# A change to a kernel

A Trainium2 kernel in Tile. Each change is traced through the code before it is run; then its result is given, and at the end why.

## The inputs

From the reference program:

~~~python
kernel_name = 'mk_gnn_resnorm_d2_gnn_r32_e14e48'
~~~

The reference program's inputs, by name, type and shape:

~~~text
x: float32 [3125, 64]
src: int32 [100000]
dst: int32 [100000]
edge_attr_3: float32 [100000, 3]
edge_weight1: float32 [100000, 1]
L0_gnn_Wi: float32 [128, 64]
L0_gnn_bi: float32 [128]
L0_gnn_Wq: float32 [4, 128, 128]
L0_gnn_bq: float32 [4, 128]
L0_gnn_Wk: float32 [4, 128, 128]
L0_gnn_bk: float32 [4, 128]
L0_gnn_Wv: float32 [4, 128, 128]
L0_gnn_bv: float32 [4, 128]
L0_gnn_Ws: float32 [4, 128, 128]
L0_gnn_bs: float32 [4, 128]
L0_gnn_Wbeta: float32 [4, 1, 384]
L0_gnn_ln_g: float32 [4, 128]
L0_gnn_ln_b: float32 [4, 128]
L0_gnn_W1: float32 [4, 512, 128]
L0_gnn_b1: float32 [4, 512]
L0_gnn_W2: float32 [4, 128, 512]
L0_gnn_b2: float32 [4, 128]
L0_gnn_Wo: float32 [64, 128]
L0_gnn_bo: float32 [64]
L1_gnn_mw1: float32 [144, 128]
L1_gnn_mb1: float32 [128]
L1_gnn_mw2: float32 [128, 64]
L1_gnn_mb2: float32 [64]
L1_gnn_uw1: float32 [128, 64]
L1_gnn_ub1: float32 [64]
L1_gnn_uw2: float32 [64, 64]
L1_gnn_ub2: float32 [64]
L1_gnn_ln_g: float32 [64]
L1_gnn_ln_b: float32 [64]
~~~

## The kernel

This version passes the check below. Parts that the changes do not touch are left out, as marked.

~~~python
from contextlib import ExitStack
import concourse.bass as bass
import concourse.tile as tile
from concourse import mybir
from concourse.masks import make_identity
from concourse._compat import with_exitstack
F32 = mybir.dt.float32
BF16 = mybir.dt.bfloat16
I32 = mybir.dt.int32
AF = mybir.ActivationFunctionType
ALU = mybir.AluOpType
AX = mybir.AxisListType
# ... lines 13 to 15 left out
P = 128
N = 3125
NT = (N + P - 1) // P
NP = NT * P
E = 100000
EP = 125
EC = E // EP
IC = 2
IS = IC * P
NR = (E + IS - 1) // IS
SR = 4
ER = (NR + SR - 1) // SR * SR * IC
NI = NR + NT - 1
GC = 4
GS = GC * P
HEADS = 8
DH = 16
DX = DH + 1
HID = 128
IB = 16
BC = IB * IC
GB = BC // GC
NBAT = (NI + IB - 1) // IB
NIT = NBAT * IB
NCH = NIT * IC
NG = NCH // GC
NC = (NCH + P - 1) // P
NCP = NC * P
DT = 4
SPB = 16
CI = 164
CC = CI * IC
# ... lines 48 to 52 left out
ORDER = [i * IC + c for c in range(IC) for i in range(GC // IC)]
GH = GC // IC * HEADS
LAG = GB + 6
IN_TILE = "tile numbers are clamped to the node tiles when they are computed"
def bcast(ap, dims):
    return bass.AP(tensor=ap.tensor, offset=ap.offset, ap=dims)
class Consts:
    def __init__(self, nc, pool):
        self.ident = pool.tile([P, P], F32, name="ident")
        make_identity(nc, self.ident)
        self.iota = pool.tile([P, P], F32, name="iota")
        nc.gpsimd.iota(self.iota, pattern=[[1, P]], base=0, channel_multiplier=0,
                       allow_small_or_imprecise_dtypes=True)
        self.ones = pool.tile([P, P], F32, name="ones")
        nc.vector.memset(self.ones, 1.0)
        self.part = pool.tile([P, 1], F32, name="part")
        nc.gpsimd.iota(self.part, pattern=[[0, 1]], base=0, channel_multiplier=1,
                       allow_small_or_imprecise_dtypes=True)
def counting_sort(tc, k, dst, dst_c, src_c, w_c, ed_d):
    nc = tc.nc
    with tc.tile_pool(name="sort", bufs=1) as one, tc.tile_pool(name="sortw", bufs=3) as work, \
# ... lines 74 to 102 left out
        for c in range(0, EC, 100):
            nc.vector.tensor_tensor(
                hot_hi[:, c:c + 100, :],
                k.iota[:EP, :NT].unsqueeze(1).to_broadcast([EP, 100, NT]),
                hi_f[:, c:c + 100].unsqueeze(2).to_broadcast([EP, 100, NT]), op=ALU.is_equal)
        def hot_lo(c, n):
            t = work.tile([EP, n, P], BF16, name=f"hot_lo{n}")
            nc.vector.tensor_tensor(
                t, k.iota[:EP, :].unsqueeze(1).to_broadcast([EP, n, P]),
                lo_f[:, c:c + n].unsqueeze(2).to_broadcast([EP, n, P]), op=ALU.is_equal)
# ... lines 113 to 122 left out
        nc.vector.tensor_scalar(upper, k.iota, k.part, None, op0=ALU.is_gt)
# ... lines 124 to 128 left out
        nc.vector.tensor_tensor_scan(tend, tot, tot, 0.0, op0=ALU.add, op1=ALU.bypass)
# ... lines 130 to 134 left out
        before = one.tile([EP, EP], F32, name="before")
        nc.vector.tensor_scalar(before, k.iota[:EP, :EP], k.part[:EP], None, op0=ALU.is_lt)
        run_ps = ps1.tile([P, NT], F32, name="run_ps")
        nc.tensor.matmul(run_ps, k.ident, base, start=True, stop=False, skip_group_check=True)
        run = base
        for c in range(0, EC, GC):
# ... lines 141 to 145 left out
            nc.vector.tensor_scalar(hot_t, lo_row, k.part, None, op0=ALU.is_equal)
            t = hot_lo(c, GC)
            rank = work.tile([EP, 2, GC], F32, name="rank")
            for i in range(GC):
# ... lines 150 to 152 left out
                nc.tensor.matmul(run_ps, t[:, i, :], hot_hi[:, c + i, :], start=False,
                                 stop=False, skip_group_check=True)
                run = work.tile([P, NT], F32, name="run")
                nc.scalar.copy(run, run_ps)
                same = work.tile([EP, EP], F32, name="same")
                nc.vector.scalar_tensor_tensor(
                    same, node_row[:, i * EP:(i + 1) * EP], dst_f[:, c + i:c + i + 1], before,
                    op0=ALU.is_equal, op1=ALU.mult, accum_out=rank[:, 0, i:i + 1])
                at = work.tile([EP, NT], F32, name="at")
                nc.vector.scalar_tensor_tensor(
                    at, at_ps[:EP], 1.0, hot_hi[:, c + i, :],
                    op0=ALU.mult, op1=ALU.mult, accum_out=rank[:, 1, i:i + 1])
            slot = work.tile([EP, GC], I32, name="slot")
            nc.vector.tensor_add(slot, rank[:, 0, :], rank[:, 1, :])
            for i in range(GC):
                st = nc.gpsimd.indirect_dma_start(
                    out=ed_d.rearrange("r (s j) -> (r s) j", j=3),
                    out_offset=bass.IndirectOffsetOnAxis(ap=slot[:, i:i + 1], axis=0),
                    in_=rec[:, c + i, :], in_offset=None)
                tc.declare_no_dep(st.ins, group="scatter", reason="each edge has its own place")
                tc.add_to_no_dep_group("scatter", st.ins)
def order_edges(tc, k, edges, dst, dst_c, src_c, w_c, dram):
    nc = tc.nc
    ed_d = dram.tile([ER, 3 * P], I32, name="ed_d")
    with tc.tile_pool(name="order", bufs=1) as one, \
# ... lines 178 to 183 left out
        nc.vector.tensor_reduce(downs, down, axis=AX.X, op=ALU.add)
# ... lines 185 to 195 left out
def sort_edges(tc, k, ed_d, keep, dram, keep2):
    nc = tc.nc
    tg = keep.tile([1, NCP // IC], I32, name="tg")
    src_i = keep.tile([P, NCP], I32, name="src_i")
    dloc = keep.tile([P, NCP], F32, name="dloc")
    last = keep2.tile([P, 2, NCP - C0], F32, name="last")
    window = keep2.tile([1, NCP - C0], I32, name="window")
    begins_d = dram.tile([NIT, IS + 1], BF16, name="begins_d")
    chain_d = dram.tile([NBAT, 2 * (IB + 1)], BF16, name="chain_d")
    goes_on = keep.tile([1, NBAT], F32, name="goes_on")
# ... lines 206 to 212 left out
    with tc.tile_pool(name="sort2", bufs=1) as one, tc.tile_pool(name="sort2w", bufs=2) as work, \
            tc.tile_pool(name="sort2p", bufs=2, space=PSUM) as ps, \
            tc.tile_pool(name="sort2q", bufs=1, space=PSUM) as ps1:
        H = ER // IC // SR
# ... lines 217 to 219 left out
        step = one.tile([H, SR], F32, name="step")
        nc.vector.tensor_copy(step, first)
        less = one.tile([H, SR], F32, name="less")
        nc.vector.tensor_single_scalar(less, step, float(DT), op=ALU.is_lt)
# ... lines 224 to 226 left out
        nc.vector.tensor_reduce(n_low, less_ps, axis=AX.X, op=ALU.add)
        nc.vector.tensor_scalar(n_low, n_low, -1.0, 0.0, op0=ALU.add, op1=ALU.max)
        nc.vector.tensor_scalar_add(n_low, n_low, float(DT))
        nc.vector.tensor_scalar(step, step, k.part[:H], None, op0=ALU.add)
        diag = one.tile([H, SR, H], F32, name="diag")
        for c in range(SR):
            nc.vector.tensor_scalar(diag[:, c, :], k.ident[:H, :H], step[:, c:c + 1],
                                    float(c * H), op0=ALU.add, op1=ALU.add)
            nc.vector.tensor_mul(diag[:, c, :], diag[:, c, :], k.ident[:H, :H])
# ... lines 236 to 243 left out
        nc.vector.tensor_single_scalar(part_i, chunk, IC - 1, op=ALU.bitwise_and)
        nc.vector.tensor_single_scalar(chunk, chunk, IC.bit_length() - 1,
# ... lines 246 to 250 left out
        nc.vector.tensor_scalar(item, item, n_low, None, op0=ALU.add)
# ... lines 252 to 256 left out
        for c in range(NC):
            upto = work.tile([P, SR * H], F32, name="upto", bufs=1)
            nc.vector.tensor_scalar(upto, steps, item[:, c:c + 1], None, op0=ALU.is_le,
                                    op1=ALU.add, accum_out=row[:, c:c + 1])
        nc.vector.tensor_scalar(row, row, -1.0, 0.0, op0=ALU.add, op1=ALU.max)
# ... lines 262 to 267 left out
        nc.vector.scalar_tensor_tensor(at_row, row, float(IC), part_f, op0=ALU.mult, op1=ALU.add)
        rec = one.tile([P, NC, P, 3], I32, name="rec")
        for c in range(NC):
            nc.gpsimd.indirect_dma_start(
                out=rec[:, c].rearrange("p s j -> p (s j)"), out_offset=None, in_=ed_d[:],
                in_offset=bass.IndirectOffsetOnAxis(ap=at_row[:, c:c + 1], axis=0))
        tdiag = one.tile([P, NC, P], F32, name="tdiag")
        for c in range(NC):
            nc.vector.tensor_scalar(tdiag[:, c, :], k.ident, tile_f[:, c:c + 1], None,
                                    op0=ALU.mult)
        for c in range(0, NC, GC):
# ... lines 279 to 283 left out
            nc.vector.tensor_scalar_min(tg[:, c * P // IC:(c + n) * P // IC],
                                        t_ps[:, :n * P:IC], float(NT - 1))
# ... lines 286 to 289 left out
        nc.vector.tensor_single_scalar(low_tile, tile_f, float(DT), op=ALU.is_lt)
        nc.vector.tensor_scalar_mul(tile_f, tile_f, float(P))
        nc.vector.tensor_sub(sl[:, 1], sl[:, 2], tile_f.unsqueeze(2).to_broadcast([P, NC, P]))
# ... lines 293 to 307 left out
        for c in range(NC):
            t_ps = ps.tile([P, 2, P], F32, name="t_ps")
            for j in range(2):
                nc.tensor.transpose(t_ps[:, j, :], sl[:, j, c, :], k.ident)
# ... lines 312 to 317 left out
        nc.vector.tensor_scalar(local, ins, -1000.0, 1000.0, op0=ALU.mult, op1=ALU.add)
        nc.vector.tensor_add(local, local, sl[:, 1, c0:])
        lo = one.tile([P, m], F32, name="lo")
        nc.vector.tensor_reduce(lo, local, axis=AX.X, op=ALU.min)
        nc.vector.tensor_scalar(lo, lo, float(P - DW), 0.0, op0=ALU.min, op1=ALU.max)
        nc.vector.tensor_sub(local, sl[:, 1, c0:], lo.unsqueeze(2).to_broadcast([P, m, P]))
        nc.vector.tensor_mul(ins, ins, low_tile[:, c0:].unsqueeze(2).to_broadcast([P, m, P]))
# ... lines 325 to 327 left out
        nc.vector.tensor_reduce(bad, wide.rearrange("p c s -> p (c s)"), axis=AX.X, op=ALU.max)
# ... lines 329 to 331 left out
        nc.vector.tensor_single_scalar(off, n_low, float(NIT - SPB * IB), op=ALU.is_lt)
# ... lines 333 to 335 left out
        n_bad = keep.tile([1, 1], I32, name="n_bad")
# ... lines 337 to 341 left out
        nc.vector.scalar_tensor_tensor(place[:, 0], place[:, 1], -float(P), sl[:, 0, c0:],
                                       op0=ALU.mult, op1=ALU.add)
        nc.vector.scalar_tensor_tensor(place[:, 1], place[:, 1], float(DW), local,
                                       op0=ALU.mult, op1=ALU.add)
        nc.vector.scalar_tensor_tensor(place[:, 1], place[:, 1], 1.0, ins,
                                       op0=ALU.add, op1=ALU.mult)
        nc.vector.tensor_scalar_add(place[:, 1], place[:, 1], -1.0)
        for c in range(m):
            t_ps = ps.tile([P, 2, P], F32, name="t_ps")
            for j in range(2):
                nc.tensor.transpose(t_ps[:, j, :], place[:, j, c, :], k.ident)
            nc.vector.tensor_copy(last[:, :, c * P:(c + 1) * P], t_ps)
        nc.vector.tensor_add(lo, lo, tile_f[:, c0:])
        for c in range(m):
            nc.vector.tensor_scalar(tdiag[:, c, :], k.ident, lo[:, c:c + 1], None, op0=ALU.mult)
# ... lines 357 to 359 left out
        nc.vector.tensor_scalar_min(window, w_ps[:, :m * P], float(DT * P - DW))
# ... lines 361 to 373 left out
        chain = one.tile([1, NBAT, 2, IB + 1], BF16, name="chain")
        nc.vector.memset(chain, -BIG)
        for d in range(3):
            col = one.tile([P, nb], F32, name=f"ccol{d}")
            if d < 2:
                nc.vector.tensor_reduce(col, begins[:, :, d:d + IS], axis=AX.X, op=ALU.min)
            else:
                nc.vector.tensor_copy(col, begins[:, :, 0])
            row_ps = ps.tile([1, nb, P], F32, name="crow")
            for b in range(nb):
                nc.tensor.transpose(row_ps[:, b, :], col[:, b:b + 1], k.ident)
            row = row_ps.rearrange("o n p -> o (n p)")[:, :NIT].rearrange(
                "o (n b) -> o n b", b=IB)
            if d == 0:
                nc.vector.tensor_copy(chain[:, :, 0, 1:], row)
            elif d == 1:
                nc.vector.tensor_copy(chain[:, :, 1, :IB - 1], row[:, :, :IB - 1])
            else:
                nc.vector.tensor_single_scalar(goes_on, row[:, :, 0], 0.0, op=ALU.is_equal)
        nc.sync.dma_start(chain_d.rearrange("n c -> (n c)").unsqueeze(0),
                          chain.rearrange("o n d b -> o (n d b)"))
    general = nc.values_load(n_bad[0:1, 0:1], min_val=0, max_val=P * 3)
    return dict(tg=tg, src_i=src_i, dloc=dloc, begins_d=begins_d, chain_d=chain_d,
                goes_on=goes_on, drow_d=drow_d, wrow_d=wrow_d, last=last, window=window,
# ... lines 398 to 405 stand in the diff
        self.into = [keep.tile([1, IB, HEADS], F32, name=f"into{i}") for i in range(2)]
        nc.vector.memset(self.into[1], -BIG)
# ... lines 408 to 414 stand in the diff
        nc.vector.tensor_copy(col, col_ps)
# ... lines 416 to 422 stand in the diff
                              row_ps.rearrange("o (b h) -> o b h", h=HEADS))
    def steps(self, n, alpha, ex):
        nc, work = self.tc.nc, self.work
        rows, after = self.rows[n % 2], self.rows[(n + 1) % 2]
        begins = work.tile([P, IS + 1], BF16, name="begins")
        nc.sync.dma_start(begins, bcast(self.s["begins_d"][n * IB:, :],
                                        [[IS + 1, IB], [0, HEADS], [1, IS + 1]]))
        chain = work.tile([1, 2, HEADS * (IB + 1)], BF16, name="chain")
        for d in range(2):
            nc.sync.dma_start(chain[:, d, :].rearrange("o (h b) -> o h b", h=HEADS),
# ... lines 433 to 449 stand in the diff
        nc.vector.tensor_copy(self.into[0].rearrange("o b h -> o h b"), state[:, :, :IB])
        nc.vector.tensor_copy(after[:, :, 0:1], state[:, :, IB:])
        col = yield from self.column(self.into[0])
        nc.vector.tensor_tensor_scan(fwd, begins[:, :IS], at_f, col, op0=ALU.add, op1=ALU.max)
        top = work.tile([P, IS], F32, name="top", bufs=1)
        def backward(init):
            nc.vector.tensor_tensor_scan(top[:, ::-1], begins[:, 1:][:, ::-1], fwd[:, ::-1], init,
                                         op0=ALU.add, op1=ALU.max)
        backward(-BIG)
        back = work.tile([1, HEADS, IB + 1], F32, name="back")
        nc.vector.memset(back[:, :, IB:], -BIG)
        yield from self.row(top[:, 0:1], back[:, :, :IB])
        flat = back.rearrange("o h b -> o (h b)")[:, ::-1]
        nc.vector.tensor_tensor_scan(flat, chain[:, 1, ::-1], flat, -BIG,
                                     op0=ALU.add, op1=ALU.max)
        nc.vector.tensor_copy(self.into[1][:, :IB - 1, :].rearrange("o b h -> o h b"),
                              back[:, :, 1:IB])
        col = yield from self.column(self.into[1])
        backward(col)
        nc.vector.tensor_sub(at_f, at_f, top)
        if n:
# ... lines 471 to 477 stand in the diff
        yield
        nc.scalar.activation(at_f, at_f, AF.Exp, scale=1.0 / DH ** 0.5)
# ... lines 480 to 496 stand in the diff
            nc.vector.tensor_scalar_add(self.scale, scale_ps, 1.0)
def tile_numbers(nc, tg, g, engines):
    i = g * GC // IC
    _, v = nc.values_load_multi_w_load_instructions(
        tg[0:1, i:i + TB], engines=engines, min_val=0, max_val=NT - 1,
        skip_runtime_bounds_check_because=IN_TILE)
    return v
def item_of(g, c):
    return (g * GC + c) // IC % TB
def node_rows(nc, s, g, work, bufs=2):
    row = work.tile([P, GS], BF16, name="hrow", bufs=bufs)
    nc.sync.dma_start(row, bcast(s["drow_d"][g * GC:, :], [[0, P], [1, GS]]))
    return row
def hot_rows(nc, k, row, work, bufs=2):
    hot = work.tile([P, GS], BF16, name="hrows", bufs=bufs)
    nc.vector.tensor_scalar(hot, row, k.part, None, op0=ALU.is_equal)
    return hot
def hot_cols(nc, k, s, g, work, bufs=2):
    hot = work.tile([P, GC, P], F32, name="hcols", bufs=bufs)
    nc.vector.tensor_tensor(
        hot, k.iota.unsqueeze(1).to_broadcast([P, GC, P]),
        s["dloc"][:, g * GC:(g + 1) * GC].unsqueeze(2).to_broadcast([P, GC, P]), op=ALU.is_equal)
    return hot
def parts(nc, work, x, out):
    rest = x
    for i in range(3):
        nc.scalar.copy(out[:, :, i, :], rest)
        if i < 2:
            left = work.tile([P, GC, HID], F32, name=f"left{i}")
            nc.gpsimd.tensor_sub(left[:, :x.shape[1]], rest, out[:, :, i, :])
            rest = left[:, :x.shape[1]]
def gather(nc, s, table, g, out, order=range(GC)):
    for x, c in enumerate(order):
        i = g * GC + c
        nc.gpsimd.indirect_dma_start(
            out=out[:, x, :], out_offset=None, in_=table[:],
            in_offset=bass.IndirectOffsetOnAxis(ap=s["src_i"][:, i:i + 1], axis=0))
def moments(tc, x, eps, work):
# ... lines 535 to 541 left out
    nc.scalar.activation(rstd, mv[:, :, 1], AF.Sqrt, bias=eps)
# ... lines 543 to 545 left out
    nc = tc.nc
    for t in range(t0, t1):
        nc.vector.tensor_scalar(out[:, t, :], x[:, t, :], mv[:, t, 0:1], rstd[:, t:t + 1],
                                op0=ALU.subtract, op1=ALU.mult)
def over_tiles(row, n):
    return row.unsqueeze(1).to_broadcast([P, n, row.shape[-1]])
def row_tile(nc, pool, row, name, bufs=None):
    n = row.shape[-1]
    t = pool.tile([P, n], F32, name=name, bufs=bufs)
# ... lines 555 to 565 stand in the diff
        if g >= AHEAD:
            gather_rows(nc, s, a, g)
        if kept == "load":
            hots[g] = work.tile([P, GS], BF16, name="hrows", bufs=4)
            nc.sync.dma_start(hots[g], a["hrows_d"][g])
        else:
            rows[g] = node_rows(nc, s, g, work, 3)
    def one_hot(g):
        if kept != "load":
            hots[g] = hot_rows(nc, k, rows.pop(g), work)
        if kept == "store":
            nc.sync.dma_start(a["hrows_d"][g], hots[g])
    def columns(g):
        if kept == "load":
            cols[g] = work.tile([P, GC, P], F32, name="hcols", bufs=4)
            nc.sync.dma_start(cols[g], a["hcols_d"][g])
    def select(g):
# ... lines 583 to 589 stand in the diff
                                 a["q"][:, bass.ds(tn["PE"][item_of(g, c)], 1), i, :],
                                 start=(i == 0), stop=(i == 2))
    def scores(g):
        n, b = divmod(g, GB)
        if b == 0:
            exs[n, "alpha"] = work.tile([P, IC, IB * HEADS], F32, name="alpha")
        kvg = a["kvg"][g % AHEAD]
        qk = work.tile([P, GC, HID], F32, name="qk", bufs=1)
        nc.vector.tensor_mul(qk, qs.pop(g), kvg[:, :, :HID])
        nc.vector.tensor_reduce(
            exs[n, "alpha"][:, :, b * GH:(b + 1) * GH],
            qk.rearrange("p (c i) (h d) -> p c (i h) d", c=IC, d=DH), axis=AX.X, op=ALU.add)
        evs[g] = work.tile([P, GC, HEADS, DX], F32, name="ev", bufs=LAG + 3)
        nc.scalar.copy(evs[g][:, :, :, :DH],
                       kvg[:, :, HID:].rearrange("p c (h d) -> p c h d", d=DH))
        if b == GB - 1:
            exs[n] = work.tile([P, IC, IB * HEADS], F32, name="ex")
            todo.append((n, maxima.steps(n, exs.pop((n, "alpha")), exs[n])))
    def advance():
        if todo:
# ... lines 610 to 612 left out
            except StopIteration:
                scales[n] = maxima.scale
                todo.pop(0)
    def weights(g):
        n, b = divmod(g, GB)
        ex = exs[n][:, :, b * GH:(b + 1) * GH]
        e = evs[g].rearrange("p (c i) h d -> p c (i h) d", c=IC)
        nc.vector.tensor_mul(e[:, :, :, :DH], e[:, :, :, :DH],
                             ex.unsqueeze(3).to_broadcast([P, IC, GH, DH]))
        nc.scalar.copy(e[:, :, :, DH], ex)
        if kept != "load":
            cols[g] = hot_cols(nc, k, s, g, work)
        if kept == "store":
# ... lines 626 to 633 stand in the diff
                             ev[:, ORDER.index(c)].rearrange("p h d -> p (h d)"),
                             start=(c % IC == 0), stop=(c % IC == IC - 1))
    def add(g):
        n, b = divmod(g, GB)
        if g % GT == 0:
            tn["DVE"] = tile_numbers(nc, s["tg"], g, [ET.DVE])
        if b == 0 and n:
            o = acc[:, bass.ds(tn["DVE"][item_of(g, 0)], 1), :, :].rearrange(
                "p t h d -> p (t h) d")
            nc.vector.tensor_mul(o, o, scales[n].unsqueeze(2).to_broadcast([P, HEADS, DX]))
        s_ps = sums.pop(g)
        for c in range(0, GC, IC):
            o = acc[:, bass.ds(tn["DVE"][item_of(g, c)], 1), :, :].rearrange(
                "p t h d -> p t (h d)")
            nc.vector.tensor_add(
                o, o, s_ps[:, c // IC:c // IC + 1].rearrange("p t h d -> p t (h d)"))
    done = 0
    def others(upto):
        nonlocal done
        upto = max(done, int(upto))
        for step in beside[done:upto]:
            step()
        done = upto
    turns = range(-3, ng + LAG + 2)
    per_turn = len(beside) / (ng + 4)
    def at(g, step):
        if 0 <= g < ng:
# ... lines 661 to 670 stand in the diff
        advance()
# ... lines 672 to 773 stand in the diff
    with tc.tile_pool(name="countw", bufs=3) as work, \
            tc.tile_pool(name="countp", bufs=2, space=PSUM) as ps:
        done = 0
        for c in range(NCH - CC, NCH):
            j = c - C0
            at_c = c - NCH + CC
            if at_c % TB == 0:
                n = min(TB, NCH - c)
                _, at = nc.values_load_multi_w_load_instructions(
                    s["window"][0:1, j:j + n], engines=[ET.DVE], min_val=0, max_val=DT * P - DW,
                    skip_runtime_bounds_check_because="windows are clamped when computed")
            hot_l = work.tile([P, P], BF16, name="hot_l")
            nc.gpsimd.tensor_scalar(hot_l, iota[:, :P], s["last"][:, 0, j:j + 1], None,
                                    op0=ALU.is_equal)
            hot_w = work.tile([P, NT * DW], BF16, name="hot_w")
            nc.vector.tensor_scalar(hot_w, iota, s["last"][:, 1, j:j + 1], None,
# ... lines 790 to 793 left out
            o = cnt[:, :, bass.ds(at[at_c % TB], DW)]
            nc.vector.tensor_add(o, o, c_ps)
            upto = len(beside) * (at_c + 1) // CC
            for step in beside[done:upto]:
                step()
            done = upto
        for d in range(DT):
            for t in range(0, NT, GC):
                n = min(GC, NT - t)
                t_ps = ps.tile([P, GC, P], F32, name="ct_ps")
                for i in range(n):
                    nc.tensor.transpose(t_ps[:, i, :], cnt[:, t + i, d * P:(d + 1) * P], k.ident)
# ... lines 806 to 809 left out
                nc.scalar.activation(log[:, :n], t_ps[:, :n], AF.Relu, bias=minus)
                nc.scalar.activation(log[:, :n], log[:, :n], AF.Ln, bias=k.ones[:, 0:1])
                nc.vector.scalar_tensor_tensor(none[:, :n], log[:, :n], DH ** 0.5, none[:, :n],
                                               op0=ALU.mult, op1=ALU.add)
                nc.sync.dma_start(mask_d[d, :, t * P:(t + n) * P],
                                  none[:, :n].rearrange("p i e -> p (i e)"))
def counters(tc, pool):
    nc = tc.nc
    cnt = pool.tile([P, NT, DT * P], F32, name="cnt")
    nc.gpsimd.memset(cnt, 0.0)
    iota_i = pool.tile([P, NT * DW], I32, name="iota_i")
    nc.gpsimd.iota(iota_i, pattern=[[1, NT * DW]], base=0, channel_multiplier=0)
    iota = pool.tile([P, NT * DW], BF16, name="iota_b")
    nc.vector.tensor_copy(iota, iota_i)
    return cnt, iota
def attention(tc, k, s, a, l):
    nc = tc.nc
    nc.gpsimd.memset(a["acc"], 0.0)
    def pools(name, batches, dense):
# ... lines 829 to 841 stand in the diff
        pools("all", NBAT, False)
BLOCKS = [range(t, min(t + GC, NT)) for t in range(0, NT, GC)]
def project(tc, k, a, ht, work, ps, tiles):
    nc = tc.nc
    wcat, bcat = a["wcat"], a["bcat"]
    n = len(tiles)
    t0 = tiles[0]
    for i, t in enumerate(tiles):
# ... lines 850 to 854 left out
        nc.scalar.copy(a["v"][:, t, :, :DH], kv[:, HID:].rearrange("p (h d) -> p h d", d=DH))
    x_ps = ps.tile([P, GC * P], F32, name="x_ps", bufs=1)
    nc.tensor.matmul(x_ps[:, :n * P], wcat[:, :HID], ht[:, :n * P], start=True, stop=True)
    nc.scalar.activation(a["kt"][:, t0 * P:(t0 + n) * P], x_ps[:, :n * P], AF.Identity,
                         bias=a["bqk"][:, 0:1])
def project_rest(tc, k, a, ht, work, ps, tiles):
    nc = tc.nc
    wcat, bcat = a["wcat"], a["bcat"]
    n = len(tiles)
    t0 = tiles[0]
    ts = slice(t0, t0 + n)
    q = work.tile([P, GC, HID], F32, name="q")
    xr = work.tile([P, GC, HID], F32, name="xr")
    for i, t in enumerate(tiles):
# ... lines 869 to 873 left out
    if t0 == 0:
        x_ps = ps.tile([P, GC * P], F32, name="x_ps", bufs=1)
        nc.tensor.matmul(x_ps[:, :DT * P], wcat[:, 2 * HID:3 * HID], ht[:, :DT * P],
                         start=True, stop=True)
        for j in range(2):
            nc.vector.tensor_scalar(a["qz"][:, j, :], x_ps[:, :DT * P], a["bqk"][:, 1:2],
                                    a["odd"][:, j:j + 1], op0=ALU.add, op1=ALU.mult)
    t_ps = ps.tile([P, GC, P], F32, name="t_ps")
    for i in range(n):
        nc.tensor.transpose(t_ps[:, i, :], ht[:, i * P:(i + 1) * P], k.ident)
    h = work.tile([P, GC, P], F32, name="h_out")
    nc.scalar.copy(h[:, :n], t_ps[:, :n])
    nc.sync.dma_start(a["h_d"][:, ts, :], h[:, :n])
    nc.sync.dma_start(a["xr_d"][:, ts, :], xr[:, :n])
    for i, t in enumerate(tiles):
        row_sum(nc, work, xr[:, i, :], a["w_xr"], a["logit_xr"][:, t:t + 1])
def row_sum(nc, work, x, w, out):
    xw = work.tile([P, HID], F32, name="xw")
    nc.vector.tensor_tensor_reduce(out=xw, in0=x, in1=w, scale=1.0, scalar=0.0, op0=ALU.mult,
                                   op1=ALU.add, accum_out=out)
# ... lines 894 to 896 left out
def out_of_first(tc, k, w, a, ht, work, ps, tiles):
    nc = tc.nc
    n = len(tiles)
# ... lines 900 to 902 left out
    xs = a["x1"][:, tiles[0]:tiles[0] + n, :]
# ... lines 904 to 916 left out
def inverse_root(nc, work, x, y):
# ... lines 918 to 922 left out
    nc.vector.tensor_scalar(y.bitcast(I32), i, -1.0, float(0x5f3759df), op0=ALU.mult, op1=ALU.add)
    t = work.tile([P, GC], F32, name="newton")[:, :n]
    for _ in range(3):
        nc.vector.scalar_tensor_tensor(t, y, -0.5, y, op0=ALU.mult, op1=ALU.mult)
        nc.vector.tensor_mul(t, t, v)
        nc.vector.scalar_tensor_tensor(y, t, 1.5, y, op0=ALU.add, op1=ALU.mult)
def node_stage(tc, k, s, w, l, a, eps, dram):
    nc = tc.nc
    acc = a["acc"]
    with tc.tile_pool(name="nodeo", bufs=1) as wp, tc.tile_pool(name="nodew", bufs=2) as work, \
# ... lines 933 to 949 left out
        def load(b):
            h_in[b] = work.tile([P, GC, HID], F32, name="h_in", bufs=3)
            ts = slice(BLOCKS[b][0], BLOCKS[b][-1] + 1)
            nc.sync.dma_start(h_in[b][:, :len(BLOCKS[b])], a["h_d"][:, ts, :])
        load(0)
        load(1)
        out = wp.tile([P, NT, HID], F32, name="out")
        rden = wp.tile([P, NT, HEADS], F32, name="rden")
        nc.vector.tensor_scalar_add(rden, acc[:, :, :, DH], 1e-16)
        nc.vector.reciprocal(rden, rden)
        logit = wp.tile([P, NT], F32, name="logit")
        for t in range(0, NT, BT):
            ts = slice(t, t + BT)
            nc.vector.tensor_mul(
                out[:, ts, :].rearrange("p t (h d) -> p (t h) d", d=DH),
                acc[:, ts, :, :DH].rearrange("p t h d -> p (t h) d"),
                rden[:, ts, :].rearrange("p t h -> p (t h)").unsqueeze(2).to_broadcast(
                    [P, BT * HEADS, DH]))
# ... lines 968 to 977 left out
        nc.scalar.activation(beta, logit, AF.Exp, scale=-1.0)
# ... lines 979 to 981 left out
        def mix(b):
            n = len(BLOCKS[b])
            ts = slice(BLOCKS[b][0], BLOCKS[b][0] + n)
            if b + 2 < len(BLOCKS):
                load(b + 2)
# ... lines 987 to 991 left out
            for i, t in enumerate(BLOCKS[b]):
                nc.vector.scalar_tensor_tensor(h[:, i, :], d[:, i, :], beta[:, t:t + 1],
                                               h[:, i, :], op0=ALU.mult, op1=ALU.add)
# ... lines 995 to 1003 left out
        def expand(b):
            n = len(BLOCKS[b])
            h = norm.pop(b)
            t_ps = ps.tile([P, GC, P], F32, name="t_ps")
            for i in range(n):
                nc.tensor.transpose(t_ps[:, i, :], h[:, i, :], k.ident)
            ht = work.tile([P, GC * P], F32, name="ht", bufs=len(BLOCKS))
            nc.scalar.activation(ht[:, :n * P], t_ps[:, :n].rearrange("p i e -> p (i e)"),
                                 AF.Identity, scale=lng, bias=lnb)
            u = work.tile([P, 4, GC * P], F32, name="u")
            for f in range(4):
# ... lines 1015 to 1017 left out
                nc.scalar.activation(u[:, f, :n * P], u_ps[:, :n * P], AF.Gelu,
                                     bias=b1[:, f:f + 1])
            ht_in[b], u_of[b] = ht, u
        def contract(b):
            n = len(BLOCKS[b])
            ht, u = ht_in[b], u_of.pop(b)
# ... lines 1024 to 1027 left out
            nc.vector.scalar_tensor_tensor(ht[:, :n * P], f_ps[:, :n * P], b2, ht[:, :n * P],
                                           op0=ALU.add, op1=ALU.add)
# ... lines 1030 to 1040 left out
        if l < 3:
            for g in range(AHEAD):
                gather_rows(nc, s, a, g)
            for b, tiles in enumerate(BLOCKS):
                project_rest(tc, k, a, ht_in[b], work, ps, tiles)
def networks(tc, k, w, eps, consts, dram, out):
    nc = tc.nc
    a = dict(h_d=dram.tile([P, NT, HID], F32, name="h_d"),
             xr_d=dram.tile([P, NT, HID], F32, name="xr_d"),
             kv_d=dram.tile([NP, 2 * HID], F32, name="kv_d0"),
             hrows_d=dram.tile([SPB * GB, P, GS], BF16, name="hrows_d"),
             hcols_d=dram.tile([SPB * GB, P, GC, P], F32, name="hcols_d"))
    with tc.tile_pool(name="net0", bufs=1) as hp:
# ... lines 1054 to 1057 left out
        a["v"] = hp.tile([P, NT, HEADS, DX], F32, name="v")
        nc.vector.memset(a["v"][:, :, :, DH:], 1.0)
        a["kt"] = hp.tile([P, NP], F32, name="kt")
        a["qz"] = hp.tile([P, 2, DT * P], F32, name="qz")
# ... lines 1062 to 1067 left out
        nc.vector.tensor_scalar(a["odd"][:, 0:1], a["odd"][:, 1:], -1.0, 1.0, op0=ALU.mult,
                                op1=ALU.add)
        ed_d = order_edges(tc, k, w["edges"], w["dst"], w["dst_c"], w["src_c"], w["w_c"], dram)
        with tc.tile_pool(name="in0", bufs=1) as one, tc.tile_pool(name="in0w", bufs=2) as work:
# ... lines 1072 to 1080 left out
            s["mask_d"] = dram.tile([DT, P, NP], F32, name="mask_d")
            def enter(tiles):
                t, n = tiles[0] * P, len(tiles) * P
# ... lines 1084 to 1088 left out
                nc.scalar.activation(ht[:, :n], h_ps[:, :n], AF.Gelu, bias=bi)
                project(tc, k, a, ht, work, ps, tiles)
                project_rest(tc, k, a, ht, work, ps, tiles)
            with tc.tile_pool(name="in0p", bufs=1, space=PSUM) as ps:
                count_edges(tc, k, s, s["mask_d"], first, minus,
                            [lambda tiles=tiles: enter(tiles) for tiles in BLOCKS])
        with tc.tile_pool(name="net0acc", bufs=1) as ap:
            a["acc"] = ap.tile([P, NT, HEADS, DX], F32, name="acc")
# ... lines 1097 to 1115 left out
def second_network(tc, k, s, w, x1, eps, dram, out):
# ... lines 1117 to 1119 left out
    with tc.tile_pool(name="net1", bufs=1) as one:
# ... lines 1121 to 1124 left out
        with tc.tile_pool(name="pre1", bufs=1) as wp, tc.tile_pool(name="pre1w", bufs=3) as work, \
# ... lines 1126 to 1129 left out
            for t in range(0, NT, GC):
                n = min(GC, NT - t)
                t_ps = ps.tile([D, GC, P], F32, name="t_ps")
                for i in range(n):
                    nc.tensor.transpose(t_ps[:, i, :], x1[:, t + i, :], k.ident)
                nc.scalar.copy(xt[:, t * P:(t + n) * P],
                               t_ps[:, :n, :].rearrange("p i e -> p (i e)"))
            for t in range(NT):
                ab_ps = ps.tile([P, 2, HID], F32, name="ab_ps")
                nc.tensor.matmul(ab_ps, xt[:, t * P:(t + 1) * P], mab, start=True, stop=True)
                at = work.tile([P, HID], F32, name="at")
                nc.scalar.copy(at, ab_ps[:, 0, :])
                nc.sync.dma_start(a_d[t * P:(t + 1) * P, :], at)
# ... lines 1143 to 1147 left out
        with tc.tile_pool(name="msg", bufs=1) as wp, tc.tile_pool(name="msgw", bufs=3) as work, \
# ... lines 1149 to 1162 left out
            for g in range(NG):
                if g % GT == 0:
                    tn = tile_numbers(nc, s["tg"], g, [ET.PE, ET.DVE])
                if g % 4 == 0:
                    rb = work.tile([P, GS], F32, name="rb", bufs=2)
                    nc.sync.dma_start(rb, bcast(s["wrow_d"][g * GC:, :],
                                                [[GS, 4], [0, 32], [1, GS]]))
                    nc.scalar.activation(rb, rb, AF.Square, bias=centre)
                    nc.scalar.activation(rb, rb, AF.Exp, scale=-4.5)
# ... lines 1172 to 1175 left out
                m_ps = ps.tile([P, GC, HID], F32, name="m_ps")
                for c in range(GC):
                    nc.tensor.matmul(m_ps[:, c, :], rb[:, c * P:(c + 1) * P], wr[:, g % 4, :],
                                     start=True, stop=False)
                    for i in range(3):
                        nc.tensor.matmul(m_ps[:, c, :], hot_n[:, c * P:(c + 1) * P],
# ... lines 1182 to 1184 left out
                nc.vector.tensor_add(m[:, :, :HID], ag, m_ps)
                nc.scalar.activation(m[:, :, :HID], m[:, :, :HID], AF.Silu)
                s_ps = ps.tile([P, GC // IC, HID + 1], F32, name="s_ps", bufs=2)
                for c in range(GC):
                    nc.tensor.matmul(s_ps[:, c // IC, :], hot_s[:, c, :], m[:, c, :],
                                     start=(c % IC == 0), stop=(c % IC == IC - 1))
                for c in range(0, GC, IC):
                    a = acc[:, bass.ds(tn[item_of(g, c)], 1), :]
                    nc.vector.tensor_add(a, a, s_ps[:, c // IC:c // IC + 1, :])
        with tc.tile_pool(name="upd", bufs=1) as wp, tc.tile_pool(name="updw", bufs=2) as work, \
# ... lines 1195 to 1213 left out
            for t in range(0, NT, GC):
                n = min(GC, NT - t)
                t_ps = ps.tile([P, GC, P], F32, name="t_ps", bufs=2)
                for i in range(n):
                    nc.vector.tensor_scalar_mul(acc[:, t + i, :HID], acc[:, t + i, :HID],
                                                rcnt[:, t + i:t + i + 1])
                    nc.tensor.transpose(t_ps[:, i, :], acc[:, t + i, :HID], k.ident)
# ... lines 1221 to 1309 left out
~~~

## The check

Each version is built for the chip and then run in the instruction-level simulator with its race detector on. The run must end, and the outputs must be finite and agree with the reference within bounds. A version can fail by a data race, a semaphore race, a deadlock, NaN or inf, wrong values, a read of memory that it has not written, or a refusal by the build. The simulator fills memory that was never written with NaN and refuses most reads of bytes that still belong to an earlier tile. Tile gives a tile its slot at its first write; tiles of one tag take their slots in the order in which the code first writes them, while other ready work may be reordered; a deadlock over slots is found when the kernel is built.

## Change 1, to the kernel above

~~~diff
--- before.py
+++ after.py
@@ -398,8 +398,8 @@
                 general=general)
 GT = TB * IC // GC
 class Maxima:
-    def __init__(self, tc, k, s, keep, ps, work):
-        self.tc, self.k, self.s, self.ps, self.work = tc, k, s, ps, work
+    def __init__(self, tc, k, s, keep, rooms, work):
+        self.tc, self.k, self.s, self.rooms, self.work = tc, k, s, rooms, work
         nc = tc.nc
         self.rows = [keep.tile([1, HEADS, IB + 1], F32, name=f"rows{i}") for i in range(2)]
         nc.vector.memset(self.rows[0], -BIG)
@@ -408,7 +408,7 @@
         self.scale = None
     def column(self, row):
         nc = self.tc.nc
-        col_ps = self.ps.tile([P, 1], F32, name="m_ps")
+        col_ps = self.rooms[2][:, :1]
         nc.tensor.transpose(col_ps, row.rearrange("o b h -> o (b h)"), self.k.ident[:1, :1])
         yield
         col = self.work.tile([P, 1], F32, name="col")
@@ -416,7 +416,7 @@
         return col
     def row(self, col, out):
         nc = self.tc.nc
-        row_ps = self.ps.tile([1, P], F32, name="m_ps")
+        row_ps = self.rooms[2][:1, :]
         nc.tensor.transpose(row_ps, col, self.k.ident)
         yield
         nc.vector.tensor_copy(out.rearrange("o h b -> o b h"),
@@ -433,17 +433,17 @@
                               bcast(self.s["chain_d"][n:, d * (IB + 1):],
                                     [[0, 1], [0, HEADS], [1, IB + 1]]))
         at = work.tile([P, IC, P], F32, name="at", bufs=1)
-        t_ps = self.ps.tile([P, IC, P], F32, name="m_ps")
         for c in range(IC):
-            nc.tensor.transpose(t_ps[:, c, :], alpha[:, c, :], self.k.ident)
+            nc.tensor.transpose(self.rooms[c], alpha[:, c, :], self.k.ident)
         yield
-        nc.scalar.copy(at, t_ps)
+        for c in range(IC):
+            nc.scalar.copy(at[:, c, :], self.rooms[c])
         at_f = at.rearrange("p c s -> p (c s)")
         yield
         fwd = work.tile([P, IS], F32, name="fwd", bufs=1)
         nc.vector.tensor_tensor_scan(fwd, begins[:, :IS], at_f, -BIG, op0=ALU.add, op1=ALU.max)
         yield from self.row(fwd[:, IS - 1:], rows[:, :, 1:])
-        state = work.tile([1, HEADS, IB + 1], F32, name="state")
+        state = work.tile([1, HEADS, IB + 1], F32, name="state", bufs=1)
         nc.vector.tensor_tensor_scan(state.rearrange("o h b -> o (h b)"), chain[:, 0, :],
                                      rows.rearrange("o h b -> o (h b)"), -BIG,
                                      op0=ALU.add, op1=ALU.max)
@@ -471,7 +471,7 @@
             gain = work.tile([1, HEADS], F32, name="gain")
             nc.vector.tensor_sub(gain, rows[:, :, 0], back[:, :, 0])
             nc.vector.tensor_scalar(gain, gain, self.s["goes_on"][:, n:n + 1], None, op0=ALU.mult)
-            node = work.tile([1, P], F32, name="node")
+            node = work.tile([1, P], F32, name="node", bufs=1)
             c = n * BC
             nc.vector.tensor_scalar(node, self.k.iota[0:1, :], self.s["dloc"][0:1, c:c + 1], None,
                                     op0=ALU.is_equal)
@@ -480,17 +480,17 @@
         if n:
             nc.scalar.activation(gain, gain, AF.Exp, scale=1.0 / DH ** 0.5)
         yield
-        t_ps = self.ps.tile([P, IC, P], F32, name="m_ps")
         for c in range(IC):
-            nc.tensor.transpose(t_ps[:, c, :], at[:, c, :], self.k.ident)
+            nc.tensor.transpose(self.rooms[c], at[:, c, :], self.k.ident)
         if n:
             nc.vector.tensor_scalar_add(gain, gain, -1.0)
         yield
-        nc.scalar.copy(ex, t_ps)
+        for c in range(IC):
+            nc.scalar.copy(ex[:, c, :], self.rooms[c])
         yield
         self.scale = None
         if n:
-            scale_ps = self.ps.tile([P, HEADS], F32, name="m_ps")
+            scale_ps = self.rooms[2][:, :HEADS]
             nc.tensor.matmul(scale_ps, node, gain, start=True, stop=True)
             yield
             self.scale = work.tile([P, HEADS], F32, name="scale")
@@ -555,11 +555,11 @@
     nc.sync.dma_start(t, bcast(row, [[0, P], [1, n]]))
     return t
 BT = 5
-def edge_sums(tc, k, s, a, batches, beside, kept, keep, work, ps, pm):
+def edge_sums(tc, k, s, a, batches, beside, kept, rooms, keep, work, ps):
     nc = tc.nc
     ng = batches * GB
     acc = a["acc"]
-    maxima = Maxima(tc, k, s, keep, pm, work)
+    maxima = Maxima(tc, k, s, keep, [room[:, -P:] for room in rooms[:3]], work)
     todo, exs, scales, tn = [], {}, {}, {}
     rows, hots, qs, evs, cols, sums = {}, {}, {}, {}, {}, {}
     def fetch(g):
@@ -583,7 +583,7 @@
         if g % GT == 0:
             tn["PE"] = tile_numbers(nc, s["tg"], g, [ET.PE])
         hot = hots.pop(g)
-        qs[g] = ps.tile([P, GC, HID], F32, name="q_ps", bufs=2)
+        qs[g] = ps.tile([P, GC, HID], F32, name="q_ps", bufs=1)
         for x, c in enumerate(ORDER):
             for i in range(3):
                 nc.tensor.matmul(qs[g][:, x, :], hot[:, c * P:(c + 1) * P],
@@ -626,8 +626,8 @@
             nc.sync.dma_start(a["hcols_d"][g], cols[g])
     def by_node(g):
         ev, hot = evs.pop(g), cols.pop(g)
-        name = ["s_ps", "d_ps0", "d_ps1"][g % 3 if g >= ng - GB else 0]
-        room = ps.tile([P, NS * P], F32, name=name, bufs=1)
+        room = g % 3 if g >= ng - GB else 0
+        room = rooms[room] if room else ps.tile([P, GS], F32, name="s_ps", bufs=1)
         sums[g] = room[:, :GC // IC * HEADS * DX].rearrange("p (i h d) -> p i h d", h=HEADS, d=DX)
         for c in range(GC):
             nc.tensor.matmul(sums[g][:, c // IC], hot[:, c, :],
@@ -661,10 +661,10 @@
             step(g)
     for g in turns:
         at(g + 3, fetch)
+        at(g, scores)
         at(g - LAG - 2, add)
         at(g + 2, one_hot)
         others(per_turn * (g + 0.5))
-        at(g, scores)
         at(g + 1, select)
         advance()
         others(per_turn * (g + 1))
@@ -672,102 +672,133 @@
         at(g - LAG + 1, columns)
         at(g - LAG, weights)
         at(g - LAG - 1, by_node)
-PAIRS = [(0, 2), (1, 3), (4, 6), (5, 7)]
-NS = 4
-def dense_steps(tc, k, s, a, keep, work, ps):
+QUADS = 2
+NS = 3
+HALVES = [range(0, NT // 2), range(NT // 2, NT)]
+UNIT = 15
+def dense_steps(tc, k, s, a, rooms, keep, work, ps):
     nc = tc.nc
     v, kt, qz = a["v"], a["kt"], a["qz"]
-    chunks = [(c, min(NS, NT - c)) for c in range(0, NT, NS)]
-    units = [(d, pair) for d in range(DT) for pair in PAIRS]
-    live = {}
+    chunks = [[(c, min(NS, half[-1] + 1 - c)) for c in half[::NS]] for half in HALVES]
+    units = [(d, y, x) for d in range(DT) for y in range(QUADS) for x in range(2)]
+    live, tops, outs = {}, {}, {}
     dense = keep.tile([P, DT, HEADS, DX], F32, name="dense")
-    av = ps.tile([P, len(PAIRS), P], F32, name="av", bufs=1)
+    av = ps.tile([P, 2, P], F32, name="av", bufs=1)
     nc.vector.memset(av, 0.0)
     def scores(u, j):
-        d, pair = units[u]
-        c, n = chunks[j]
+        d, y, x = units[u]
+        c, n = chunks[x][j]
         if j == 0:
-            live[u] = dict(mx=work.tile([P, 2, len(chunks)], F32, name="mx"), sm=[], s_ps={},
-                           t_ps={}, pt={})
+            live[u] = dict(mx=work.tile([P, 4, len(BEGIN)], F32, name="mx"), sm=[], t_ps={}, pt={})
         mask = work.tile([P, NS * P], F32, name="mask", bufs=2)
         nc.sync.dma_start(mask[:, :n * P], s["mask_d"][d, :, c * P:(c + n) * P])
-        s_ps = [ps.tile([P, NS * P], F32, name=f"d_ps{i}", bufs=1) for i in range(2)]
-        for i, h in enumerate(pair):
-            r = slice(h // 2 * 32, h // 2 * 32 + 32)
-            nc.tensor.matmul(s_ps[i][:, :n * P], qz[r, h % 2, d * P:(d + 1) * P],
+        for i in range(4):
+            r = slice(i * 32, i * 32 + 32)
+            nc.tensor.matmul(rooms[i][:, :n * P], qz[r, y, d * P:(d + 1) * P],
                              kt[r, c * P:(c + n) * P], start=True, stop=True)
-        live[u]["s_ps"][j] = s_ps, mask
-    def masked(u, j):
-        n = chunks[j][1]
-        s_ps, mask = live[u]["s_ps"].pop(j)
-        sm = work.tile([P, 2, NS * P], F32, name="sm", bufs=9)
-        live[u]["sm"].append(sm)
-        for i in range(2):
+        live[u]["mask"] = mask
+    def masked(u, j, heads):
+        n = chunks[units[u][2]][j][1]
+        mask = live[u]["mask"]
+        if heads[0] == 0:
+            sm = work.tile([P, 4, n * P], F32, name=f"sm{n}", bufs=6 if n == NS else 1)
+            live[u]["sm"].append(sm)
+        for i in heads:
             nc.vector.tensor_tensor_reduce(
-                out=sm[:, i, :n * P], in0=s_ps[i][:, :n * P], in1=mask[:, :n * P], scale=1.0,
-                scalar=-3.0e38, op0=ALU.add, op1=ALU.max, accum_out=live[u]["mx"][:, i, j:j + 1])
+                out=live[u]["sm"][j][:, i], in0=rooms[i][:, :n * P], in1=mask[:, :n * P],
+                scale=1.0, scalar=-3.0e38, op0=ALU.add, op1=ALU.max,
+                accum_out=live[u]["mx"][:, i, j:j + 1])
     def maxima(u):
-        top = work.tile([P, 2], F32, name="dtop")
-        nc.vector.tensor_reduce(top, live[u]["mx"], axis=AX.X, op=ALU.max)
+        d, y, x = units[u]
+        if (y, x) == (0, 0):
+            tops[d] = work.tile([P, 2, QUADS, 4], F32, name="dtop")
+        top = tops[d][:, x, y, :]
+        nc.vector.tensor_reduce(top, live[u]["mx"][:, :, :len(chunks[x])], axis=AX.X, op=ALU.max)
         nc.vector.tensor_scalar(top, top, -1e20, -1.0 / DH ** 0.5, op0=ALU.max, op1=ALU.mult)
-        live[u]["top"] = top
     def exps(u, j, i):
-        n = chunks[j][1]
+        d, y, x = units[u]
         sm = live[u]["sm"][j]
-        nc.scalar.activation(sm[:, i, :n * P], sm[:, i, :n * P], AF.Exp,
-                             scale=1.0 / DH ** 0.5, bias=live[u]["top"][:, i:i + 1])
-    def turn(u, i):
-        t_ps = ps.tile([P, 2, 2, P], F32, name="pt_ps", bufs=1)
-        for x in range(min(2, NT - 2 * i)):
-            t = 2 * i + x
-            sm = live[u]["sm"][t // NS]
-            for y in range(2):
-                nc.tensor.transpose(t_ps[:, x, y, :], sm[:, y, t % NS * P:(t % NS + 1) * P],
-                                    k.ident)
-        live[u]["t_ps"][i] = t_ps
-    def turned(u, i):
-        n = min(2, NT - 2 * i)
-        pt = work.tile([P, 2, 2, P], F32, name="pt")
-        nc.scalar.copy(pt[:, :n], live[u]["t_ps"].pop(i)[:, :n])
-        live[u]["pt"][i] = pt
-    def weigh(u, i):
-        d, pair = units[u]
-        pt = live[u]["pt"].pop(i)
-        for x in range(min(2, NT - 2 * i)):
-            t = 2 * i + x
-            for y, h in enumerate(pair):
-                r = (2 * x + y) * 32
-                nc.tensor.matmul(av[r:r + DX, u % len(PAIRS), :], v[:, t, h, :], pt[:, x, y, :],
-                                 start=(i == 0), stop=(t + 2 >= NT))
+        nc.scalar.activation(sm[:, i], sm[:, i], AF.Exp, scale=1.0 / DH ** 0.5,
+                             bias=tops[d][:, x, y, i:i + 1])
+    def turn(u, t):
+        t_ps = ps.tile([P, 4, P], F32, name="pt_ps", bufs=1)
+        sm = live[u]["sm"][t // NS]
+        for i in range(4):
+            nc.tensor.transpose(t_ps[:, i, :], sm[:, i, t % NS * P:(t % NS + 1) * P], k.ident)
+        live[u]["t_ps"][t] = t_ps
+    def turned(u, t):
+        pt = work.tile([P, 4, P], F32, name="pt")
+        nc.scalar.copy(pt, live[u]["t_ps"].pop(t))
+        live[u]["pt"][t] = pt
+    def weigh(u, t):
+        d, y, x = units[u]
+        pt = live[u]["pt"].pop(t)
+        for i in range(4):
+            nc.tensor.matmul(av[i * 32:i * 32 + DX, u % 2, :], v[:, HALVES[x][t], 2 * i + y, :],
+                             pt[:, i, :], start=(t == 0), stop=(t == len(HALVES[x]) - 1),
+                             skip_group_check=True)
+    def keep_sums(u):
+        d, y, x = units[u]
+        if (y, x) == (0, 0):
+            outs[d] = work.tile([P, QUADS * 2, P], F32, name="dout", bufs=1)
+        nc.scalar.copy(outs[d][:, 2 * y + x, :], av[:, u % 2, :])
+        live.pop(u)
+    def scale(d):
+        top = tops[d]
+        least = work.tile([P, QUADS, 4], F32, name="least")
+        nc.vector.tensor_tensor(least, top[:, 0], top[:, 1], op=ALU.min)
+        nc.vector.tensor_sub(top, least.unsqueeze(1).to_broadcast([P, 2, QUADS, 4]), top)
+        nc.scalar.activation(top, top, AF.Exp)
     def result(d):
-        out = work.tile([P, len(PAIRS), P], F32, name="dout", bufs=1)
-        nc.scalar.copy(out, av)
-        t_ps = ps.tile([P, len(PAIRS), 2, 2, 32], F32, name="pt_ps", bufs=1)
-        for j in range(len(PAIRS)):
-            nc.tensor.transpose(t_ps[:, j].rearrange("p x y d -> p (x y d)"), out[:, j, :],
-                                k.ident)
-        o = dense[:, d].rearrange("p (a y b) d -> p a b y d", a=2, b=2)
-        for a_ in range(2):
-            nc.scalar.copy(o[:, a_], t_ps[:, 2 * a_:2 * a_ + 2, 0, :, :DX])
-            nc.vector.tensor_add(o[:, a_], o[:, a_], t_ps[:, 2 * a_:2 * a_ + 2, 1, :, :DX])
-    NH = (NT + 1) // 2
-    NC_ = len(chunks)
+        out = outs.pop(d)
+        t_ps = ps.tile([P, QUADS, 2, 4, 32], F32, name="pt_ps", bufs=1)
+        for j in range(QUADS * 2):
+            nc.tensor.transpose(t_ps[:, j // 2, j % 2].rearrange("p i d -> p (i d)"),
+                                out[:, j, :], k.ident)
+        top = tops.pop(d)
+        o = dense[:, d].rearrange("p (i y) d -> p y i d", y=2)
+        part = work.tile([P, QUADS, 4, DX], F32, name="dpart", bufs=1)
+        for y in range(QUADS):
+            for x, to in enumerate((o, part)):
+                nc.vector.tensor_mul(to[:, y], t_ps[:, y, x, :, :DX],
+                                     top[:, x, y].unsqueeze(2).to_broadcast([P, 4, DX]))
+        for y in range(QUADS):
+            nc.vector.tensor_add(o[:, y], o[:, y], part[:, y])
+    BEGIN = [0, 3, 6, 9, 11]
+    EXPS = 14
+    TURN = 18
     def slot(i):
-        def due(at, count, step):
-            u, j = divmod(i - at, 15)
-            if 0 <= u < len(units) and j < count:
-                step(u, j)
-        due(19, NH, weigh)
-        due(0, 2 * NC_, lambda u, j: scores(u, j // 2) if j % 2 == 0 else None)
-        due(18, NH, turned)
-        due(15, 2 * NC_, lambda u, j: exps(u, j // 2, j % 2))
-        due(17, NH, turn)
-        due(1, 2 * NC_, lambda u, j: masked(u, j // 2) if j % 2 == 0 else None)
-        due(14, 1, lambda u, j: maxima(u))
-        due(19 + NH, 1, lambda u, j: result(units[u][0]) if u % len(PAIRS) == len(PAIRS) - 1
+        def due(at, step):
+            u, left = divmod(i - at, UNIT)
+            if left == 0 and 0 <= u < len(units):
+                step(u)
+        def each(at, step, count):
+            for u in range(max(0, (i - at) // UNIT - 2), min(len(units), (i - at) // UNIT + 1)):
+                t = i - at - u * UNIT
+                if 0 <= t < count(u):
+                    step(u, t)
+        def tiles(u):
+            return len(HALVES[units[u][2]])
+        each(TURN + 2, weigh, tiles)
+        for j, at in enumerate(BEGIN):
+            due(at, lambda u: scores(u, j) if j < len(chunks[units[u][2]]) else None)
+        each(TURN + 1, turned, tiles)
+        each(EXPS, lambda u, t: [exps(u, n // 4, n % 4) for n in range(20) if n * 13 // 20 == t
+                                 and n // 4 < len(chunks[units[u][2]])], lambda u: 13)
+        each(TURN, turn, tiles)
+        for j, at in enumerate(BEGIN):
+            for later in range(2):
+                due(at + 1 + (later if j < 4 else 0),
+                    lambda u: masked(u, j, [2 * later, 2 * later + 1])
+                    if j < len(chunks[units[u][2]]) else None)
+        due(EXPS - 1, maxima)
+        due(TURN + 2 + len(HALVES[1]), keep_sums)
+        last = len(units) // DT - 1
+        due(EXPS + 2, lambda u: scale(units[u][0]) if u % (last + 1) == last else None)
+        due(TURN + 3 + len(HALVES[1]), lambda u: result(units[u][0]) if u % (last + 1) == last
             else None)
-        due(19 + NH, 1, lambda u, j: live.pop(u))
-    return dense, [lambda i=i: slot(i) for i in range(15 * (len(units) - 1) + 20 + NH)]
+    return dense, [lambda i=i: slot(i)
+                   for i in range(UNIT * (len(units) - 1) + TURN + 4 + len(HALVES[1]))]
 def count_edges(tc, k, s, mask_d, first, minus, beside):
     nc = tc.nc
     cnt, iota = first
@@ -829,13 +860,14 @@
         with tc.tile_pool(name=name + "k", bufs=1) as keep, \
                 tc.tile_pool(name=name + "w", bufs=2) as work, \
                 tc.tile_pool(name=name + "p", bufs=1, space=PSUM) as ps:
+            rooms = [ps.tile([P, GS], F32, name=f"room{i}") for i in range(4)]
             if dense:
-                sums, beside = dense_steps(tc, k, s, a, keep, work, ps)
-                edge_sums(tc, k, s, a, batches, beside, "load" if l else "store", keep, work, ps,
-                          ps)
+                sums, beside = dense_steps(tc, k, s, a, rooms, keep, work, ps)
+                edge_sums(tc, k, s, a, batches, beside, "load" if l else "store", rooms, keep,
+                          work, ps)
                 nc.vector.tensor_copy(a["acc"][:, :DT], sums)
             else:
-                edge_sums(tc, k, s, a, batches, [], None, keep, work, ps, ps)
+                edge_sums(tc, k, s, a, batches, [], None, rooms, keep, work, ps)
     with tc.If(s["general"] == 0) as arm:
         pools("some", SPB, True)
     with arm.Else():
~~~

### Trace

1. The hunks in order.
- `Maxima.__init__`, `column`, `row`, `steps`: the pool tile `m_ps` gives way to `self.rooms[0..2]`, slices of persistent PSUM tiles. `state` and `node` go to `bufs=1`.
- `edge_sums`: a `rooms` argument, with Maxima taking `room[:, -P:]`. `q_ps` goes from two buffers to one. `by_node` uses `rooms[1]`, `rooms[2]` or `s_ps`. In the turn loop `scores` moves before `add`.
- `dense_steps`: rewritten with `NS = 3`, two halves of the node tiles, four heads per unit, `BEGIN`, `EXPS`, `TURN`, and masks held in `live[u]["mask"]`.
- `pools`: four `room{i}` tiles of one bank each.

2. PSUM space. The dense arm has 4 rooms, `q_ps` 1, `s_ps` 1, `av` 1 (256 fp32, padded to a bank) and `pt_ps` 1, which is 8 banks. The PSUM page of the Trainium skill gives 8 banks per partition. It fits exactly, and the other arm needs 6.

3. Columns inside a room. `GS` is 512. Dense scores use at most `NS * P` = 384 columns, 0 to 383. Maxima uses `room[:, -P:]`, 384 to 511. `by_node` uses 2*8*17 = 272 columns, 0 to 271. Maxima and the other two are therefore disjoint in columns, while dense scores and `by_node` overlap in rooms 1 and 2.
Can they be live together? ng = 16*8 = 128 and `LAG` = 14. `by_node(ng-8)` = `by_node(120)` runs at turn 120+15 = 135. `others(per_turn * (g + 1))` reaches the end of `beside` when g+1 = ng+4, at turn 131. Dense work is issued before `by_node` takes those rooms, and tracked accesses order the rest.

4. `q_ps` with one buffer. At turn g, `at(g, scores)` does `qs.pop(g)` and the multiply, and later in the same turn `at(g + 1, select)` first writes the next `q_ps`. The reader precedes the next writer in code order, so the move of `scores` is what makes one slot enough. No slot cycle arises here.

5. Accumulation bits in a shared bank. A start matmul clears bits over the bank, not data. Maxima transposes, the scale matmul and the dense scores are all single-instruction groups (`start=True, stop=True`), so losing bits costs nothing. In `by_node` the pairs c=0,1 and c=2,3 are issued without another group between them, and the last maxima batch (about 12 advances at two per turn, from turn 127) ends before turn 135.

6. Row tiles. `column` transposes a one-partition row into `rooms[2]`, while dense scores for i=2 write that same bank from partitions 64 to 95. The Trainium skill's PSUM page warns that two TensorE writes from different row tiles into one bank may collide. How wide a tile the one-row transpose takes is not printed, so this remains a possible conflict, not a certain one.

7. `sm` slots. Halves are tiles 0..11 and 12..24. `half[::NS]` gives starts 0,3,6,9 (four chunks of 3) and 12,15,18,21,24 (four chunks of 3 and one of 1). Within a unit `sm3` is first written at slots 1,4,7,10, and chunk j is last read by `turn` at 18+3j+2 = 20,23,26,29. The next unit writes at 16,19,22,25. With six buffers the seventh write (22) needs the first release (20), and the eighth (25) needs the second (23). This holds. `sm1` is written at 12 and read at 30, and it is next written 30 slots later, at 42.

8. The scores-to-masked handover. Each `scores(u, j)` overwrites all four rooms and sets `live[u]["mask"] = mask`; only one mask is remembered per unit. Is every `masked(u, j, ...)` issued before `scores(u, j+1)`?
`due(at + 1 + (later if j < 4 else 0), ...)` gives these slots within a unit:
- j=0: scores 0, masked 1 and 2; next scores at 3.
- j=1: scores 3, masked 4 and 5; next at 6.
- j=2: scores 6, masked 7 and 8; next at 9.
- j=3: scores 9, masked 10 (heads 0,1) and 11 (heads 2,3); next scores at 11.
- j=4: scores 11, masked 12 for both pairs.
The pair j=3, heads 2,3 and `scores(u, 4)` meet in one slot.

9. Order inside slot 11. In `slot`, the loop `for j, at in enumerate(BEGIN): due(at, lambda u: scores(u, j) ...)` comes before the loop that calls `masked`. `due` calls its step at once, so j is not bound late. For x=0, `4 < len(chunks[0])` is 4 < 4, false, so unit 0 is safe. For x=1, `len(chunks[1])` is 5, so unit 1 (d=0, y=0, x=1) fires both at i = 15+11 = 26: first `scores(1, 4)`, then `masked(1, 3, [2, 3])`.

10. What the machine does at i = 26. `scores(1, 4)` has c=24, n=1. It takes a fresh `mask` of 384 columns and loads only `mask[:, :n * P]`, columns 0 to 127. It writes `rooms[i][:, :128]` and replaces `live[1]["mask"]`. Then `masked(1, 3, [2, 3])` has n=3 and reads `rooms[2][:, :384]` and `mask[:, :384]`. Columns 128 to 383 of that mask were never written for this tile. With `bufs=2` its slot last belonged to the mask of j=2, fully written with 384 columns, so those bytes still belong to an earlier tile.

11. Could scheduling rescue it? The mask object is chosen when the Python runs, so the operand of the instruction is the partly written tile on every schedule. The room contents would be wrong as well: columns 0 to 127 of `rooms[2]` and `rooms[3]` hold node tile 24's scores instead of tile 21's. Each odd unit repeats this.

12. Remaining places. In `keep_sums`, `av[:, u % 2, :]` is copied at 20+13 = 33, and the next unit of the same parity starts its weighing at 50, so no overlap arises. The zeroed gap rows of `av` are only read. `scale(d)` at slot 16 of the last unit comes in code after that unit's `exps` at slots 14 to 16, but exps go on to slot 26 and use `tops[d][:, x, y, i]` as bias. `scale` subtracts and exponentiates `top` in place. That would give later exps of units 6 and 7 of d a changed bias, a second fault giving wrong values. It is issued later (first at 7*15+16 = 121) than slot 26.

13. Weighing. The row-tile sharing of step 6 is possible only. The in-place `scale` of step 12 is certain but later and yields finite errors. The read in step 10 is certain on every schedule and comes first, in unit 1. It is forecast that the simulator refuses the read of mask columns 128 to 383, which still belong to an earlier tile. The build has no evident reason to object before that.

Verdict before the run: it reads memory that it has not written, or goes out of bounds (chance of passing: 3 in 100).

### Result

The version read memory that it had not written, or went out of bounds.

~~~text
RuntimeError: Attempt to read data for sbuf tensor mask_18013 (id: 4722) accessed memory that's potentially conflicting with
  - mask_17846 (line 693, id: 4705)
~~~

## Trying a fix

Steps 9 and 10 found it: `mask_18013` is the tile read, partly loaded by `scores(1, 4)`; `mask_17846`, id 4705, line 693, is the slot's earlier owner. Both j=3 pairs need slot 10. Step 12's early `scale` is mended too.

~~~diff
--- before.py
+++ after.py
@@ -789,5 +789,5 @@
         for j, at in enumerate(BEGIN):
             for later in range(2):
-                due(at + 1 + (later if j < 4 else 0),
+                due(at + 1 + (later if j < 3 else 0),
                     lambda u: masked(u, j, [2 * later, 2 * later + 1])
                     if j < len(chunks[units[u][2]]) else None)
@@ -795,5 +795,5 @@
         due(TURN + 2 + len(HALVES[1]), keep_sums)
         last = len(units) // DT - 1
-        due(EXPS + 2, lambda u: scale(units[u][0]) if u % (last + 1) == last else None)
+        due(EXPS + 13, lambda u: scale(units[u][0]) if u % (last + 1) == last else None)
         due(TURN + 3 + len(HALVES[1]), lambda u: result(units[u][0]) if u % (last + 1) == last
             else None)
~~~

All four heads of chunk 3 are now read at slot 10, before `scores(u, 4)` replaces the mask and rooms at 11. `scale` moves to slot 27, after the last `exps` at 26 and before `result` at 34. Tile counts, first-write order and space stay as they were. The remaining risks are the row-tile sharing of step 6 and faults in the left-out lines, so a pass is likely but not certain. Chance of passing: 77 in 100.

The patched version failed with a data race.

~~~text
PsumBankConflict: PSUM bank conflict (core 0): PE WRITE(room2_17201) and the earlier PE WRITE(room2_17201) both use PSUM bank 2, partitions 0-31, and nothing orders them: the earlier instruction is PE instruction #1478 and engine PE is only synchronized with PE instructions through #1470. PSUM collision: two Tensor Engine matmuls from different row tiles (stationary operands at SBUF partitions 0 and 64, tiling mode 32x128) write the same PSUM bank quadrant (partitions 0-127 and 0-127) without ordering. The PE array runs different row tiles of one tiling mode concurrently; on trn2 this is NRT error 1004 (PSUM_COLLISION) at 4 or more fp32 columns per matmul and silently wrong sums at 1-2 columns. Order the two with a semaphore wait, or put them on different banks. (neuron-cc's scheduler fences such pairs, in a pass concourse does not run; Tile serializes the accesses to each PSUM bank.)
[cut]
~~~

### A second try, on top of the first

The refused mask read is gone; a fault it hid, foreseen in step 6, now shows. Two PE writes to `room2_17201`, #1478 and an earlier one, come from row tiles 0 and 64 in mode 32x128. Row 64 is dense `scores` for i=2. Row 0 is a one-partition matmul: `column`'s transpose, or the `node`/`gain` product, both in `self.rooms[2]`, which change 1 made the same bank. Disjoint columns do not help, and Tile gives two PE writes queue order only. The one-partition writes need a bank whose dense scores also use row tile 0: `rooms[0]`, where i=0. Reordering the list given to `Maxima` moves both, with `row`; the two wide transposes, on all 128 rows, take rooms 1 and 2. The message's tail is cut.

~~~diff
--- before.py
+++ after.py
@@ -560,5 +560,5 @@
     ng = batches * GB
     acc = a["acc"]
-    maxima = Maxima(tc, k, s, keep, [room[:, -P:] for room in rooms[:3]], work)
+    maxima = Maxima(tc, k, s, keep, [rooms[i][:, -P:] for i in (1, 2, 0)], work)
     todo, exs, scales, tn = [], {}, {}, {}
     rows, hots, qs, evs, cols, sums = {}, {}, {}, {}, {}, {}
~~~

In each room the 32-row matmuls now come from one row tile only: 0, 32, 64 and 96. The remaining sharers use all 128 rows, a pairing rooms 0 and 1 already had. `by_node` never takes room 0, so the scale matmul cannot fall between its groups. Columns, banks and slots are unchanged. A check on mixed row-tile modes, or wrong values that both faults hid, could still fail it. Chance of passing: 80 in 100.

The patched version passed the check.

The runs bear out both repairs, with no order beyond need; the `scale` hunk was not tested alone, and the patched version was not run on a chip. Chunk 3 loses its split over two slots. "#1478 and an earlier one" is false: #1478 is the earlier. "Both j=3 pairs need slot 10" is too strong, since chunk 4 could start later; "need a bank" likewise, since the message also allows a semaphore wait. "Columns, banks and slots are unchanged" holds for the banks only in their number: the second try moves each of the three scratch places to another room, and so to another bank.

## Why change 1 failed

For the first fault the simulator's rule decides: it refuses most reads of bytes that still belong to an earlier tile, and `masked`'s read of the mask is one of them. Before the change, `live[u]["s_ps"][j] = s_ps, mask` kept each chunk's tiles under its own key.

For the second, the PSUM page of the Trainium skill holds that TensorE writes from different row tiles of one tiling mode must not meet in one bank and quadrant; queue order does not keep them apart. Before the change `m_ps` was a pool tile of its own, and two live PSUM tiles never share a bank.

A chip would be harmed by the first fault too: by the code, entries `i` = 2 and 3 (heads 4 and 6 in unit 1) would get stale mask columns, and the first 128 columns of `rooms[2]` and `rooms[3]` would hold tile 24's scores in place of tile 21's. Not run. The second can end in error 1004 or in wrong data.

The trace in hindsight. The forecast was right. Steps 8 to 10 decided it.

Step 6's doubt proved real: once the mask read was cured, the race detector refused that sharing, and its message gives the mode that the step could not. The step names only `column`'s transpose; the `scale_ps` matmul has one-partition operands in `rooms[2]` too, and the message does not tell which of them it met.

Step 12 is false in "later exps of units 6 and 7 of d" and "first at 7*15+16 = 121". There are 16 units, 4 per d, so `last` is 3 and `scale` first runs at 3*15+16 = 61. Unit 2's exps end at 53, so only unit 3's, at 62 to 71, get the changed bias. That fault is real in the code, was never shown by a run, and is gone from the patched version. The ranking holds, as 61 is after 26.

Step 4 is false in "the move of `scores` is what makes one slot enough": before the change `at(g, scores)` already stood before `at(g + 1, select)`, and the move only puts it before `add`, `one_hot` and the first `others`. Its conclusion that one slot is enough stands.

Step 13's "yields finite errors" is a guess.

To carry over. When a staggered schedule keeps its current tile under one key per unit, check for each chunk, the short last one included, that every reader runs before the next writer replaces the entry, counting the order of calls within a shared slot. When scratch moves into a shared PSUM bank, compare the row tiles and tiling modes of all matmuls that write there: disjoint columns are not enough, and writes from different row tiles of one tiling mode into one bank and quadrant need a wait or an explicit drain between them or different banks.
